# A change to a kernel

A Trainium2 kernel in raw Bass. Each change is traced through the code before it is run; then its result is given, and at the end why.

## The inputs

The reference program's inputs, by name, type and shape:

~~~text
x: float32 [8, 64, 224, 224]
L0_conv_W_id: float32 [64, 64, 3, 3]
L0_conv_b_id: float32 [64]
L0_conv_W_dl: float32 [64, 64]
L0_conv_b_dl: float32 [64]
L0_conv_W_al: float32 [64, 64]
L0_conv_b_al: float32 [64]
L0_conv_W1_low: float32 [4, 64]
L0_conv_W2_low: float32 [64, 4]
L0_conv_W_dh: float32 [192, 192]
L0_conv_b_dh: float32 [192]
L0_conv_W_ah: float32 [192, 192]
L0_conv_b_ah: float32 [192]
L0_conv_W1_high: float32 [12, 192]
L0_conv_W2_high: float32 [192, 12]
L0_conv_W_enc: float32 [64, 256, 3, 3]
L0_conv_b_enc: float32 [64]
~~~

## The kernel

This version passes the check below. Parts that the changes do not touch are left out, as marked.

~~~python
from collections import namedtuple
from contextlib import ExitStack
import numpy as np
import concourse.bass as bass
from concourse import mybir
ALU = mybir.AluOpType
ACT = mybir.ActivationFunctionType
AX = mybir.AxisListType
F32 = mybir.dt.float32
F16 = mybir.dt.float16
B, C, H, W = 8, 64, 224, 224
HW = H * W
G = 32
P = 128
HALF = H // 2
EPS = 1e-5
TAPS = 9
WP = W + 2
R = 8
# ... lines 20 to 26 stand in the diff
NSET = 6
VR = 2 * R
LB = B - 1
CR = 8
NCH = HALF // CR
PER = CR // 2
ER = 8
NE = H // ER
EH = ER + 2
CH = 4
NTILE = W // 4
# ... lines 38 to 42 left out
EN = ER * W // 2
D_EVEN_AT = 6952
# ... lines 45 to 50 left out
SX = CR * W
ROWS = HR * P
DEC_LO = [-0.07576571478927333, -0.02963552764599851, 0.49761866763201545, 0.8037387518059161,
          0.29785779560527736, -0.09921954357684722, -0.012603967262037833, 0.0322231006040427]
DEC_HI = [-0.0322231006040427, -0.012603967262037833, 0.09921954357684722, 0.29785779560527736,
# ... lines 56 to 58 left out
NK = len(MX)
NF = 7
SUM_L = float(np.sum(DEC_LO) ** 3)
SUM_H = float(np.sum(DEC_LO) ** 2 * np.sum(DEC_HI))
NG = 2 * NF
NS1 = 2 * H + NG
SUBBAND = [1, 2, 3]
Programs = namedtuple("Programs", "sync tensor scalar vector gpsimd")
Link = namedtuple("Link", "cleared einv_ready b32_in act_rows dve_rows first_split emx emax_part emax_all spread_max sx stat_in unit")
Ahead = namedtuple("Ahead", "load weights_load dummies pads norms spread build normed high full split edges root partners sets spread_rows clear first_seed conv_first conv_rest")
def input_transform():
    at = np.array([[p ** k for p in NODES] + [1.0 if k == 3 else 0.0] for k in range(4)])
    g = np.array([[p ** k for k in range(3)] for p in NODES] + [[0.0, 0.0, 1.0]])
    system = np.array([at[m] * g[:, k] for m in range(4) for k in range(3)])
    wanted = np.array([[float(j == m + k) for j in range(NI)] for m in range(4) for k in range(3)])
    b = np.linalg.lstsq(system, wanted, rcond=None)[0]
    b[np.abs(b) < 1e-12] = 0.0
    b[5] /= STEP ** 3
    return b
def constants():
# ... lines 79 to 85 left out
    low, high = circulant(DEC_LO, 4) @ level2, circulant(DEC_HI, 4) @ level2
# ... lines 87 to 90 left out
    moved = np.concatenate([low.T @ basis.T, high.T @ basis.T], axis=1)
    fh = np.concatenate([low.T[:, :HR], moved[:, :NF], high.T[:, :HR], moved[:, NF:], low.T[:, HR:], high.T[:, HR:]], axis=1)
    fw = np.zeros((H, 2, NI, NTILE))
    bt = input_transform()
    for t in range(NTILE):
        for j in range(NI):
            if 0 <= 4 * t - 1 + j < W:
                fw[:, 0, :, t] += low[4 * t - 1 + j][:, None] * bt[:, j]
                fw[:, 1, :, t] += high[4 * t - 1 + j][:, None] * bt[:, j]
# ... lines 100 to 136 left out
def conv_preact(nc, t, out):
    x = t["x"]
    scratch = nc.dram_tensor("row_filtered", (2, HALF, H, P), F32, kind="Internal").ap()
    with ExitStack() as top:
        def sb(stack, name, shape, dt=F32):
            return stack.enter_context(nc.sbuf_tensor(name, shape, dt))
        def sem(stack, name):
            return stack.enter_context(nc.semaphore(name))
        ps = top.enter_context(nc.psum_tensor("ps", [P, 8, 512], F32))
        psum = [ps[:, i, :] for i in range(8)]
        partner = sb(top, "partner", [P, 3, P])
        mv_all = sb(top, "mv_all", [P, LB, 2])
        norm_all = sb(top, "norm_all", [P, B, 2])
        w_max = sb(top, "w_max", [P, 1])
        b_id = sb(top, "b_id", [P, 1])
        big = sb(top, "big", [P, 2 * ROWS])
        early, e_map = big[:, 0:2 * SX], big[:, 2 * SX:2 * ROWS]
        rows = [big[0:HALF, k * ROWS:k * ROWS + ROWS].rearrange("w (r s c) -> w r s c", r=HR, s=2) for k in range(2)]
        pool_of = sb(top, "pool_of", [P, C * W])
        e_max = sb(top, "e_max", [P, 4])
        einv = sb(top, "einv", [P, 1])
        emx = sb(top, "emx", [P, 7])
        unit = sb(top, "unit", [P, 1])
        shift = sb(top, "shift", [P, 4])
        rows_out = [sem(top, f"rows_out{k}") for k in range(2)]
        step_in = [sem(top, f"step_in{k}") for k in range(2)]
        with ExitStack() as mid:
            images, ahead = main(nc, x, t, out, ps, psum, sb, sem, top, pool_of, early, e_map, partner, mv_all, norm_all, w_max, unit)
            shared = [sb(mid, f"shared{k}", [P, NI * 3 * C]) for k in range(2)]
# ... lines 166 to 173 left out
            assert late + 4 * C <= ROWS
            xg = [pool_of[0:HALF, GS * g:GS * g + GS].rearrange("h (a c w) -> h a c w", a=2, c=CG) for g in range(NGR)]
            at = [0]
            def carve(lanes, n, dt, pattern, **sizes):
                v = pool_of[0:lanes, at[0]:at[0] + n]
                at[0] += n
                return (v if dt is F32 else v.bitcast(dt)).rearrange(pattern, **sizes)
            s_in = [carve(HALF, 2 * CH * P, F32, "w (h r e) -> w h r e", h=2, r=CH) for k in range(2)]
            scale_row = carve(P, C, F32, "p c -> p c")
            bias_row = carve(P, 2 * C, F32, "p (s c) -> p s c", s=2)
            halo_hl = carve(HALF, 2 * P, F16, "w (h k e) -> w h k e", h=2, k=2)
            assert at[0] <= 2 * GS
            fw = carve(HALF, 2 * 2 * VW, F16, "w (h b n) -> w h b n", h=2, b=2)
            assert at[0] <= 3 * GS
            s_hl = [carve(HALF, 2 * CH * P, F16, "w (h r k e) -> w h r k e", h=2, r=CH, k=2) for k in range(2)]
            in_second = at[0] - 2 * CH * P
            halo = pool_of[0:HALF, in_second:in_second + 2 * P].rearrange("w (h r e) -> w h r e", h=2, r=1)
            assert in_second + 2 * P <= 3 * GS <= at[0]
            inside = carve(P, 3 * NTILE, F16, "p (a b n) -> p a b n", a=3, b=2)
            spot = at[0]
            assert spot == D_EVEN_AT - 4 * MN and 3 * GS <= spot <= 4 * GS - 7 * C
            ab = carve(P, 4 * MN, F32, "p (k a n) -> p k a n", k=2, a=2)
            d_even = carve(P, 2 * EH * VW, F16, "p (b r s n) -> p b r s n", b=2, r=EH, s=2)
            bw = carve(P, 2 * C, F16, "p (i e) -> p i e", i=4)
            records7 = carve(P, NREC * 6, F32, "p (n k) -> p n k", k=6)
            assert at[0] <= SMALL_AT
# ... lines 200 to 208 left out
            sx = [early[:, SX // 2 * i:SX // 2 * i + SX // 2] for i in range(4)]
# ... lines 210 to 214 left out
            with ExitStack() as pre:
                u_sum = sb(pre, "u_sum", [HALF, 2, NG, C])
                mv = sb(pre, "mv", [HALF, C, 2])
# ... lines 218 to 222 left out
                c3 = {n: placed[n] if n in placed else sb(pre, n, list(t[n].shape)) for n in names}
                first = before_maps(nc, x, t, scratch, psum, sb, sem, rows, rows_out, step_in, xg, pool_of, spot, u_sum, mv, names, c3, partner, fw, halo, s_in,
                                    s_hl, halo_hl, shared, spare, w_max, b_id, scale_row, bias_row, norm_all, u32, b32, even,
                                    inside, e_max, einv, top, d_even, bw, link)
            maps = encoder(nc, x, t, scratch, rows[1], rows_out, step_in, ps, psum, sb, sem, top, weff, u32, b32, bn, b16, shift, inside, e_max, einv, b_id, early,
                           e_map, mv_all, fw, s_in, s_hl, halo_hl, d_even, ab, bw, records7, scale_row, bias_row, ahead, link)
# ... lines 229 to 260 left out
def shifted_rows(engine, v, bias_row):
    bias = bias_row[0:HALF, :, :].rearrange("w s c -> w (s c)").unsqueeze(1)
# ... lines 263 to 266 left out
def before_maps(nc, x, t, scratch, psum, sb, sem, rows, rows_out, step_in, xg, pool_of, spot, u_sum, mv, names, c3, partner, fw, halo, s_in,
# ... lines 268 to 270 left out
    with ExitStack() as s1:
# ... lines 272 to 277 left out
        root = sb(s1, "root", [P, 1])
# ... lines 279 to 288 left out
        diag = shared[1][0:C, 0:2 * C].rearrange("p (k c) -> p k c", k=2)
# ... lines 290 to 362 left out
        after = {"mean": 3, "variance": 9, "project": 15, "weigh": 23, "squeeze": 29, "excite": 33, "bias": 39,
                 "weights0": 45, "weights1": 49, "weights2": 53, "weights3": 57}
        stage_at = {n: s for s, n in after.items()}
        small, low_bank = psum[7], psum[6]
        def sync(sp):
            def load(k):
                wc, g = k // NGR, k % NGR
                for a, b, signal in ((0, 2, pair_in), (2, CG, group_in[0])) if k == 0 else ((0, CG, group_in[g]),):
                    for hc in range(2):
                        src = x[0, g * CG + a:g * CG + b, hc * HALF:hc * HALF + HALF, wc * HALF:wc * HALF + HALF]
                        sp.dma_start(xg[g][:, hc, a:b, :], src.rearrange("c h w -> h c w")).then_inc(signal, 16)
# ... lines 374 to 387 left out
            for s in range(2):
                sp.dma_start(w32[C * s:C * s + C, :, :], t["w_id"]).then_inc(w_in, 16)
# ... lines 390 to 423 left out
            for lane in (0, 32):
                sp.dma_start(b32[lane:lane + 6, :], brow.rearrange("a k y i e -> a (k y) (i e)")).then_inc(b32_in, 16)
# ... lines 426 to 431 left out
        def tensor(pe):
# ... lines 433 to 477 left out
            def bias():
# ... lines 479 to 545 left out
        def scalar(act):
            def excite():
# ... lines 548 to 551 left out
                act.activation(was_low, c3["wa_low"][:, :], ACT.Identity, scale=sg[0:C, 0:1]).then_inc(was_ready, 1)
                act.activation(bs[0:C, 0:1], c3["ba"][0:C, 0:1], ACT.Identity, scale=sg[0:C, 0:1]).then_inc(was_ready, 1)
# ... lines 554 to 558 left out
            def bias():
                act.wait_ge(sum_ready, 6)
                act.wait_ge(brow_zero, 1)
                for j, v in enumerate((-7 / 9, 14 / 9, 2 / 9, 28 / 27)):
                    act.activation(brow[:, 0, :, j, :], s_taps, ACT.Copy, scale=v).then_inc(brow_ready, 1)
                act.wait_ge(e_done, 1)
                for j, kx, v in ((0, 0, -1.0), (3, 2, -64 / 27)):
                    for n in range(2):
                        g = psum[6 + n][0:1, 0:CUT[n + 1] - CUT[n]].rearrange("p (y x e) -> p y x e", x=3, e=C)
                        act.activation(brow[:, 1, 2 * n:2 + n, j, :], g[:, :, kx, :], ACT.Copy, scale=v).then_inc(ends_ready, 1)
# ... lines 569 to 600 left out
        def vector(dve):
# ... lines 602 to 606 left out
            def spread(pairs):
# ... lines 608 to 622 left out
            def mean():
# ... lines 624 to 629 left out
                dve.tensor_tensor(dev[:, 0, :], dev[:, 0, :], mv[:, :, 1], ALU.add).then_inc(dev_ready, 1)
                step(dve.tensor_tensor_reduce(masked[:, 0, :], gm, c3["ident"][:, :], -1.0, 0.0, ALU.mult, ALU.add,
                                              neg_m[:, 0:1]))
            def variance():
# ... lines 634 to 636 left out
                dve.tensor_tensor_reduce(masked[:, 1, :], gvar.rearrange("p g a -> p (g a)"), c3["ident"][:, :],
                                         1.0, 0.0, ALU.mult, ALU.add, lane_var[:, 0:1]).then_inc(var_ready, 1)
            def second_project():
# ... lines 640 to 648 left out
                scale, shift = norm_all[:, 0, 0:1], norm_all[:, 0, 1:2]
# ... lines 650 to 665 left out
            def weigh():
# ... lines 667 to 672 left out
                dve.tensor_tensor(y[:, :], yd[:, :], yb[:, :], ALU.add).then_inc(y_ready, 1)
# ... lines 674 to 683 left out
            def bias():
# ... lines 685 to 771 left out
        def gpsimd(pool):
# ... lines 773 to 776 left out
            pool.tensor_tensor(root[:, :], lane_var[:, :], mhalf[:, :], ALU.pow).then_inc(root_ready, 1)
# ... lines 778 to 795 left out
def encoder(nc, x, t, scratch, rows_last, rows_out, step_in, ps, psum, sb, sem, top, weff, u32, b32, bn, b16, shift, inside, e_max, einv, b_id, early, e_map,
            mv_all,
            fw, s_in, s_hl, halo_hl, d_even, ab, bw, records, scale_row, bias_row, ahead, link):
    cleared, einv_ready, b32_in, act_rows, dve_rows, first_split, emx, _, _, spread_max, sx, stat_in, unit = link
    with ExitStack() as s4:
        d = [d_even, sb(s4, "d_odd", [P, 2, EH, 2, VW], F16)]
# ... lines 802 to 819 left out
        conv_done = sem(top, "conv_done")
# ... lines 821 to 827 left out
        map_done = sem(top, "map_done")
# ... lines 829 to 848 left out
        def part_of(n):
            v = e_map[:, n * EN:(n + 1) * EN] if n < NE else early[:, (n - NE) * EN:(n - NE + 1) * EN]
# ... lines 851 to 856 left out
        def sync(sp):
            def load(u):
                if u == HALF // CH - 1:
                    sp.wait_ge(rows_out[1], 80)
                sp.wait_ge(s_split, u - 3)
                for wc in range(2):
                    sp.dma_start(s_in[u % 2][:, wc, 0:rows_of(u), :].rearrange("w r e -> w (r e)"),
                                 scratch[wc, :, CH * u + 1:CH * u + 1 + rows_of(u), :].rearrange("w r e -> w (r e)"))\
                      .then_inc(step_in[u % 2], 16)
# ... lines 866 to 879 left out
            for u in (4, 5):
                load(u)
# ... lines 882 to 884 left out
            for step in range(NE):
                for i in range(CPS):
                    if i in (1, CPS - 1) and 2 * step + 6 + i // 2 // 3 < NU:
                        load(2 * step + 6 + i // 2 // 3)
# ... lines 889 to 891 left out
                    write(step + 1)
            sp.wait_ge(gen_done, tile_of(NE - 2, ER - 1))
            sp.wait_ge(aggregated, LB)
            ahead.weights_load(sp)
            for k in range(2):
# ... lines 897 to 902 stand in the diff
                if tile in (0, 1, 1 + CH):
                    pe.wait_ge(first_split, 1 + (tile + CH - 1) // CH)
                if tile == 1:
                    pe.wait_ge(act_rows, 5 * C // 2)
                    pe.wait_ge(dve_rows, 3 * C // 2)
# ... lines 908 to 938 left out
            def conv(step, bank, pair):
                n = step % 2
                for place, i in enumerate(pair):
# ... lines 942 to 944 left out
                    for k, (a, b, sw, ky) in enumerate(pieces):
                        if step == 0 and place == 0 and k == 0:
                            pe.wait_ge(cleared, 3)
                            pe.wait_ge(weights_high, PAIRS.index(pair) + 1)
                        if step == 0 and place == 0 and k == 12:
                            pe.wait_ge(weights_low, PAIRS.index(pair) + 1)
# ... lines 951 to 964 left out
            for step in range(NE):
# ... lines 966 to 976 left out
                if step == NE - 1:
                    pe.wait_ge(pads_set, 1)
                    ahead.clear(pe, d[1][:, 0, 2, :, :].rearrange("p s w -> p (s w)"), range(4))
                    ahead.spread_rows(pe)
# ... lines 981 to 983 left out
                if step == NE - 2:
                    pe.wait_ge(aggregated, LB)
                    ahead.partners(pe)
# ... lines 987 to 989 left out
                conv(step, 6, (3, 4)).then_inc(conv_done, 1)
                if step:
                    pe.wait_ge(z_done, step)
                conv(step, 4, (0, 5)).then_inc(conv_done, 1)
            ahead.conv_first(pe)
            pe.wait_ge(ab_done, NE)
            pe.wait_ge(z_done, NE)
            ahead.conv_rest(pe)
        def scalar(act):
# ... lines 999 to 1007 left out
            def put(step):
# ... lines 1009 to 1012 left out
                for k in range(4):
                    ins = act.activation(o[:, k, :], z_of(step)[:, k, :], ACT.Identity, scale=e_max[:, k:k + 1], bias=b_id[:, 0:1])
                ins.then_inc(map_done, 1)
            def scale(step):
# ... lines 1017 to 1024 left out
                for k in (3, 1, 2):
                    ins = act.activation(side[:, k, :], ab[:, k % 2, 1, :], ACT.Identity, scale=2.0 ** k, bias=shift[:, k:k + 1])
                ins.then_inc(scaled, 1)
            def positive(step):
                act.wait_ge(z_done, step + 1)
                act.activation(side_of(step), z_of(step), ACT.Relu, scale=99.0).then_inc(pos_done, 1)
            def copy_second(step):
                act.wait_ge(conv_done, 2 * step + 1)
# ... lines 1033 to 1036 left out
                act.activation(ab[:, 1, :, :], ps[:, 5:7, MN:2 * MN], ACT.Identity, bias=shift[:, 0:1]).then_inc(second_copied, 1)
            def high_weights(g):
                act.activation(of_nodes(weff[0], g), of_nodes(u32, g), ACT.Identity, scale=einv[:, 0:1]).then_inc(weights_high, 1)
            def full_weights(g):
                act.activation(of_nodes(u32, g), of_nodes(u32, g), ACT.Identity, scale=einv[:, 0:1]).then_inc(weights_full, 1)
            def bias():
                act.wait_ge(cleared, 3)
                act.activation(bw[0:6, :, :].rearrange("p i e -> p (i e)"), b32[0:6, :], ACT.Identity, scale=einv[0:6, 0:1])
                act.activation(b16[32:38, :], b32[32:38, :], ACT.Identity, scale=einv[32:38, 0:1])
                act.activation(bn[0:38, :], b32[0:38, :], ACT.Identity, scale=einv[0:38, 0:1]).then_inc(bias_high, 1)
            def inner_bias():
                act.wait_ge(bias_summed, 1)
                for k, v in enumerate((1 / 2, 17 / 6, -13 / 18, 371 / 54)):
                    act.activation(shift[:, k:k + 1], psum[7][:, P:P + 1], ACT.Copy, scale=v * 9 / 14).then_inc(shift_set, 1)
            def between(tile):
                if tile == 2:
                    act.wait_ge(einv_ready, 1)
                if tile == 10:
                    bias()
                if tile in (2, 7, 13):
                    high_weights((2, 7, 13).index(tile))
# ... lines 1058 to 1064 left out
            for step in range(NE):
                m = (step + 1) % 2
                if step:
                    act.wait_ge(conv_done, 2 * step)
# ... lines 1069 to 1096 left out
                if step == 0:
                    split_hi(5)
                    for k in range(4):
                        act.activation(e_max[:, k:k + 1], emx[:, 6:7], ACT.Copy, scale=0.01 * STEP ** k).then_inc(e_max_set, 1)
                if step == NE - 1:
                    ahead.high(act, 1)
                    scale(step)
                    ahead.full(act, 1)
# ... lines 1105 to 1108 left out
            act.wait_ge(map_done, NE)
        def vector(dve):
# ... lines 1111 to 1115 left out
            def stat(j):
# ... lines 1117 to 1123 left out
                ins = dve.bn_stats(records[:, 2 * (k % CHN) + i, :], sx[k % 4][:, i * NT:i * NT + NT])
# ... lines 1125 to 1129 left out
            def pairs(step):
                dve.wait_ge(second_copied, step + 1)
                dve.tensor_tensor(ab[:, 0, :, :], ps[:, 5:7, 0:MN], ab[:, 1, :, :], ALU.add)
                ins = dve.tensor_tensor(ab[:, 1, :, :], ps[:, 5:7, 0:MN], ab[:, 1, :, :], ALU.subtract)
                ins.then_inc(ab_done, 1)
            def outer(step):
                dve.wait_ge(z_part, step + 1)
                dve.wait_ge(conv_done, 2 * step + 2)
                z = z_of(step)
                dve.tensor_tensor(z[:, 0, :], psum[4][:, 0:MN], z[:, 0, :], ALU.add)
                dve.tensor_tensor(z[:, 3, :], psum[4][:, MN:2 * MN], z[:, 3, :], ALU.add).then_inc(z_done, 1)
            ahead.dummies(dve)
            for k in range(FIRST):
                lo(k, 0, 1 + k)
            for step in range(NE):
                m = (step + 1) % 2
                if step and step + 1 < NE:
                    dve.wait_ge(conv_done, 2 * step)
# ... lines 1148 to 1157 left out
                if step == NE - 1:
                    outer(step - 1)
                    dve.wait_ge(conv_done, 2 * NE - 2)
                    dve.wait_ge(carried, NE - 1)
                    dve.wait_ge(stat_used, NCK)
                    ahead.spread(dve)
                    ahead.pads(dve)
                    ahead.build(dve)
                    ahead.split(dve, 0)
# ... lines 1167 to 1169 left out
                if step == NE - 2:
                    ahead.norms(dve)
# ... lines 1172 to 1175 left out
            ahead.split(dve, 1)
            outer(NE - 1)
        def gpsimd(pool):
# ... lines 1179 to 1195 left out
            def inner(step):
# ... lines 1197 to 1204 left out
                pool.tensor_tensor(z[:, 0, :], ab[:, 0, 0, :], ab[:, 0, 1, :], ALU.add)
                pool.wait_ge(scaled, step + 1)
                for k in (3, 1, 2):
                    ins = pool.tensor_tensor(z[:, k, :], side[:, k, :], ab[:, k % 2, 0, :], ALU.add)
                ins.then_inc(z_part, 1)
            def both_rows(step):
                pool.wait_ge(map_done, step + 1)
                if step % NB in MINIMAL:
                    rows = e_map[:, step * EN:(step + 1) * EN].rearrange("p (g q w) -> p g q w", g=2, q=2)
                    pool.tensor_tensor(rows[:, :, 1, :], rows[:, :, 1, :], rows[:, :, 0, :], ALU.add).then_inc(map_summed, 1)
            def leaky(step):
                pool.wait_ge(pos_done, step + 1)
                pool.tensor_tensor(z_of(step), z_of(step), side_of(step), ALU.add).then_inc(leaky_done, 1)
# ... lines 1218 to 1233 left out
            for step in range(NE):
# ... lines 1235 to 1250 left out
                if step == NE - 2:
                    pool.wait_ge(gen_done, tile_of(NE - 2, ER - 1))
                    pool.wait_ge(stat_used, NCK)
                    pool.wait_ge(leaky_done, step)
                    ahead.edges(pool)
                    ahead.root(pool)
                    ahead.sets(pool)
            inner(NE - 1)
            leaky(NE - 1)
            both_rows(NE - 2)
            both_rows(NE - 1)
        return Programs(sync, tensor, scalar, vector, gpsimd)
def main(nc, x, t, out, ps, psum, sb, sem, top, pool_of, early, e_map, partner, mv_all, norm_all, w_max, unit):
# ... lines 1264 to 1270 stand in the diff
            return tail[:, late[0] - n:late[0]]
        def f16_rows(v, rows):
            return v.bitcast(F16).rearrange("p (r w) -> p r w", r=rows)
        def pooled(at, n):
            return pool_of[:, at:at + n]
        def weights_of(v):
            return v.bitcast(F16).rearrange("p (h s k e) -> p h s k e", h=2, s=NSET, k=3)
        AT_HI0 = D_EVEN_AT
        AT_W0 = AT_HI0 + 3 * HI_N
# ... lines 1280 to 1303 stand in the diff
        small = [SMALL_AT]
        def tiny(n):
            small[0] += n
            assert small[0] <= C * W
            return pool_of[:, small[0] - n:small[0]]
        quad = tiny(8 * LB).rearrange("p (a j k) -> p a j k", a=4, k=2)
        gsum = tiny(2 * LB).rearrange("p (k j) -> p k j", k=2)
        gmean, gvar, half7, root = [tiny(LB) for _ in range(4)]
        dev, dev2 = [tiny(4 * LB).rearrange("p (a j) -> p a j", a=4) for _ in range(2)]
        newt = tiny(2 * LB).rearrange("p (k j) -> p k j", k=2)
        x_in = [sem(top, f"x_in{i}") for i in range(XS)]
        weights_in = sem(top, "weights_in")
# ... lines 1316 to 1326 left out
        sums_split = sem(top, "sums_split")
# ... lines 1328 to 1334 left out
        twice_ready = sem(top, "twice_ready")
        m1_done = sem(top, "m1_done")
        b_seeded = sem(top, "b_seeded")
# ... lines 1338 to 1341 left out
        stored = [sem(top, f"stored{i}") for i in range(2)]
        partners_done = sem(top, "partners_done5")
        chain = sem(top, "chain")
        var_ready = sem(top, "var_ready5")
        root_ready = sem(top, "root_ready5")
        normed = sem(top, "normed")
        sets_made = sem(top, "sets_made")
        rows_spread = sem(top, "rows_spread")
        building = sem(top, "building")
        built = sem(top, "built")
        TOP, BOTTOM = 0, NB - 1
        up, dn = slice(0, C), slice(C, P)
        ND, NW = B * len(DIRECT), B * len(MINIMAL)
        def direct(j):
            return divmod(j, len(DIRECT))[0], DIRECT[j % len(DIRECT)]
        def minimal(j):
            return divmod(j, len(MINIMAL))[0], MINIMAL[j % len(MINIMAL)]
        def place_d(j):
            return 2 * j - 1 if j else 0
        def place_w(j):
            return min(2 * j + 2, ND + NW - 1)
        def band_at(k):
            return minimal(k // 2 - 1 + k % 2) if k == ND + NW - 1 or k and k % 2 == 0 else direct((k + 1) // 2)
        def fill_of(i, b):
            if b == TOP:
                return 2 * i if i else 1
            return 2 * i + 3 if i < B - 1 else 2 * B
        def load(sp, k):
            if k >= ND + NW:
                return
            i, b = band_at(k)
            if k >= XS:
                sp.wait_ge(split_done, k - XS + 1)
            for s in (1, 0):
                lo_row, hi_row = 0, RH
                if b == TOP and s == 0:
                    lo_row = 1
                if b == BOTTOM and s == 1:
                    hi_row = RH - 1
                row0 = HALF * s + R * b - 1
                sp.dma_start(xs[k % XS][C * s:C * s + C, lo_row * W:hi_row * W],
                             x[i, :, row0 + lo_row:row0 + hi_row, :].rearrange("c h w -> c (h w)")).then_inc(x_in[k % XS], 16)
        def landed(engine, k):
# ... lines 1385 to 1391 stand in the diff
        def high(act, j):
            i, b = direct(j)
            k = place_d(j)
            landed(act, k)
            if b == TOP:
# ... lines 1397 to 1399 left out
            act.activation(x_hi[j % 2][:, :, 1:1 + W], xs[k % XS].rearrange("p (r w) -> p r w", w=W), ACT.Identity,
                           scale=norm_all[:, i, 0:1], bias=norm_all[:, i, 1:2]).then_inc(hi_ready, 1)
        def full(act, j):
            i, b = direct(j)
            v = xs[place_d(j) % XS]
            act.activation(v, v, ACT.Identity, scale=norm_all[:, i, 0:1], bias=norm_all[:, i, 1:2]).then_inc(full_ready, 1)
        def split(dve, j):
            i, b = direct(j)
# ... lines 1408 to 1410 left out
            ins = dve.tensor_tensor(x_lo[p][:, :, 1:1 + W], xs[place_d(j) % XS].rearrange("p (r w) -> p r w", w=W),
                                    x_hi[p][:, :, 1:1 + W], ALU.subtract)
            if b == TOP:
# ... lines 1414 to 1416 left out
                ins = dve.memset(x_lo[p][up, 0, :], 0.0)
            ins.then_inc(split_done, 1)
        def seed_direct(act, j, g):
            i, b = direct(j)
            if j:
                act.wait_ge(g_read, 2 * j - 1 + g)
            act.activation(g_bank[g], e_rows[:, :, b, g, :, :].rearrange("p r q w -> p r (q w)"), ACT.Identity,
                           scale=lane(r_out, i), bias=lane(mean_r, i)).then_inc(g_seeded, 1)
        def first_seed(act):
# ... lines 1426 to 1428 left out
        def pads(dve):
            for p in range(2):
                for buf in (x_hi[p], x_lo[p]):
                    dve.memset(buf[:, :, 0:1], 0.0)
                    dve.memset(buf[:, :, WP - 1:WP], 0.0).then_inc(pads_set, 1)
        def dummies(dve):
            dve.memset(half7, -0.5).then_inc(dummies_set, 1)
        def norms(dve):
# ... lines 1437 to 1445 left out
            step(dve.tensor_reduce(gsum[:, 0, :], quad[:, :, :, 0].rearrange("p a j -> p j a"), AX.X, ALU.add))
# ... lines 1447 to 1451 left out
            step(dve.tensor_tensor(dev[:, :, :], dev2[:, :, :], quad[:, :, :, 1], ALU.add))
            step(dve.tensor_reduce(gsum[:, 1, :], dev[:, :, :].rearrange("p a j -> p j a"), AX.X, ALU.add))
            dve.tensor_scalar(gvar[:, :], gsum[:, 1, :], 0.25, EPS, ALU.mult, ALU.add).then_inc(var_ready, 1)
            dve.wait_ge(root_ready, 1)
            step(dve.tensor_tensor(newt[:, 0, :], root[:, :], root[:, :], ALU.mult))
            step(dve.tensor_tensor(newt[:, 1, :], newt[:, 0, :], gvar[:, :], ALU.mult))
            step(dve.tensor_scalar(newt[:, 0, :], newt[:, 1, :], -0.5, 1.5, ALU.mult, ALU.add))
            step(dve.tensor_tensor(norm_all[:, 1:B, 0], root[:, :], newt[:, 0, :], ALU.mult))
            step(dve.scalar_tensor_tensor(norm_all[:, 1:B, 1], gmean[:, :], -1.0, norm_all[:, 1:B, 0], ALU.mult, ALU.mult))
# ... lines 1461 to 1467 left out
            dve.tensor_scalar(mean_r2, mean_r, 2.0, None, ALU.mult)
            dve.tensor_scalar(v_half, v_one, 0.5, None, ALU.mult)
            dve.tensor_scalar(v_neg, v_one, -0.5, None, ALU.mult)
            dve.wait_ge(weights_in, 48)
            for i in range(B):
                ins = dve.tensor_scalar(diag[:, i, :], ident[0:C, :], r_out[0:C, i:i + 1], None, ALU.mult)
            ins.then_inc(normed, 1)
        def partners(pe):
# ... lines 1476 to 1479 left out
        def spread_rows(pe):
            pe.wait_ge(normed, 1)
            pe.matmul(psum[7][:, 0:B * C], unit[0:C, 0:1].broadcast_to((C, P)), diag.rearrange("p i e -> p (i e)"), start=True, stop=True)\
              .then_inc(rows_spread, 1)
        def spread(dve):
            dve.wait_ge(rows_spread, 1)
            dve.tensor_copy(r_rows.rearrange("p i e -> p (i e)"), psum[7][:, 0:B * C]).then_inc(building, 1)
        def sets(pool):
            count = [0]
            def step(ins):
                count[0] += 1
# ... lines 1491 to 1497 stand in the diff
            step(pool.tensor_tensor(of(4), of(3), of(1), ALU.subtract))
            step(pool.tensor_tensor(of(3), of(3), of(1), ALU.add))
            step(pool.tensor_scalar(of(4), of(4), 0.5, None, ALU.mult))
# ... lines 1501 to 1512 stand in the diff
                ins = dve.scalar_tensor_tensor(v[:, s, 1, :], ident, lane(a, i), v[:, s, 1, :], ALU.mult, ALU.add)
            ins.then_inc(building, 1)
            dve.wait_ge(building, n + 2)
            hi, lo = [wt[i % 2][:, k, 3 * h:3 * h + 3, :, :].rearrange("p s k e -> p (s k e)") for k in range(2)]
            w32 = v.rearrange("p s k e -> p (s k e)")
            dve.tensor_copy(hi, w32).then_inc(building, 1)
            dve.wait_ge(building, n + 3)
            dve.tensor_tensor(lo, w32, hi, ALU.subtract).then_inc(building, 1)
            dve.wait_ge(building, n + 4)
            dve.sem_inc(building, 1)
        def build(dve):
            for h in range(2):
                build_part(dve, 0, h)
        def clear(pe, data, banks):
            for k in banks:
                mm = pe.matmul(psum[k][:, 0:NT], data[:, 0:P], data[:, 0:NT], start=True, stop=True)
            mm.then_inc(banks_set, 1)
        def product(pe, i, s, v, rows_of, bank, last):
            for kx in range(3):
                for h, u in ((0, 0), (1, 0), (0, 1)):
                    for r in range(2):
                        lanes = slice(C * r, C * r + C)
                        for k in range(2):
                            mm = pe.matmul(psum[bank + r][C * k:C * k + C, 0:NT], wt[i % 2][lanes, h, s, kx, :],
                                           v[u][lanes, rows_of(k), kx:kx + W], start=False, stop=last and kx == 2 and u == 1, skip_group_check=True)
            return mm
        def row(pe, j, g, ky):
            i, b = direct(j)
            return product(pe, i, ky, (x_hi[j % 2], x_lo[j % 2]), lambda k: slice(4 * k + 2 * g + ky, 4 * k + 2 * g + ky + 2), 2 * g, ky == 2)
        def first_direct(pe, j):
            pe.wait_ge(split_done, place_d(j) + 1)
            pe.wait_ge(g_seeded, 2 * j + 1)
            if direct(j)[1] == TOP:
                pe.wait_ge(building, 10 * direct(j)[0] + 11)
# ... lines 1547 to 1557 left out
        def product_m2(pe, j):
            pe.wait_ge(sums_split, j + 1)
            pe.wait_ge(a_seeded, j + 1)
            sums_product(pe, j, 4, lambda k: slice(12 + 2 * k, 14 + 2 * k)).then_inc(m2_done, 1)
        def product_m1(pe, j):
            pe.wait_ge(twice_ready, j + 1)
            sums_product(pe, j, 3, lambda k: slice(8 + 2 * k, 10 + 2 * k)).then_inc(m1_done, 1)
        def product_m0(pe, j):
            pe.wait_ge(b_seeded, j + 1)
# ... lines 1567 to 1570 left out
        def conv_first(pe):
# ... lines 1572 to 1574 left out
        def conv_rest(pe):
            clear(pe, x_hi[0].rearrange("p r w -> p (r w)"), range(4, 8))
            last_direct(pe, 0)
        def edges(pool):
            pool.memset(xs[0][up, 0:W], 0.0).then_inc(filled, 1)
        def root_of(pool):
            pool.wait_ge(dummies_set, 1)
            pool.wait_ge(var_ready, 1)
            pool.tensor_tensor(root, gvar, half7, ALU.pow).then_inc(root_ready, 1)
        def sync(sp):
            def store(i, b, p):
                for s in range(2):
                    for k in range(2):
                        row0 = HALF * s + R * b + 4 * k
                        sp.dma_start(out[i, :, row0:row0 + 4, :].rearrange("c h w -> c (h w)"),
                                     stage[p][C * k:C * k + C, s, :, :].rearrange("c g n -> c (g n)")).then_inc(stored[p], 16)
            def store_direct(j):
                sp.wait_ge(g_read, 2 * j + 2)
                store(*direct(j), 0)
            def store_minimal(j):
# ... lines 1595 to 1608 stand in the diff
        def scalar(act):
            def diffs_high(j):
                i, b = minimal(j)
                act.wait_ge(diffs_ready, j + 1)
                if j:
                    act.wait_ge(odd_done, j)
                act.activation(v_hi[:, 0:R, 1:1 + W], xs[place_w(j) % XS][:, 0:R * W].rearrange("p (r w) -> p r w", w=W), ACT.Identity,
                               scale=norm_all[:, i, 0:1]).then_inc(diffs_hi, 1)
            def sums_high(j):
                i, b = minimal(j)
                act.wait_ge(sums_ready, j + 1)
                if j:
                    act.wait_ge(m1_done, j)
                act.activation(v_hi[:, R:VR, 1:1 + W], sums.rearrange("p (r w) -> p r w", w=W), ACT.Identity,
                               scale=norm_all[:, i, 0:1]).then_inc(sums_hi, 1)
            def double(j):
                i, b = minimal(j)
# ... lines 1626 to 1632 stand in the diff
                if j:
                    act.wait_ge(stored[1], 64 * j)
                act.activation(stage[1][:, :, :, 0:W], a_bank.rearrange("p r (g w) -> p r g w", g=2), ACT.Identity,
                               scale=lane(m_out, i)).then_inc(even_read, 1)
            def seed_minimal(j):
                i, b = minimal(j)
                if j:
                    act.wait_ge(even_read, j)
                act.activation(a_bank.rearrange("p r (g w) -> p r g w", g=2), e_rows[:, :, b, :, 0, :], ACT.Identity,
                               scale=lane(r_out, i), bias=lane(mean_r, i)).then_inc(a_seeded, 1)
            act.wait_ge(banks_set, 2)
            for q in range(-1, NW):
                if q >= 0:
                    diffs_high(q)
                if q >= 0 and q + 2 < ND:
                    high(act, q + 2)
                if q >= 0:
                    double(q)
                if q >= 0 and q + 2 < ND:
                    full(act, q + 2)
                if q + 2 < ND:
                    seed_direct(act, q + 2, 0)
                if q + 1 < NW:
                    sums_high(q + 1)
                if q >= 0:
                    even_rows(q)
                if q + 1 < NW:
                    seed_minimal(q + 1)
                if q + 2 < ND:
                    seed_direct(act, q + 2, 1)
        def vector(dve):
# ... lines 1664 to 1669 stand in the diff
                v = xs[k % XS].rearrange("p (r w) -> p r w", w=W)
                odd, even = v[:, 1:R:2, :], v[:, 2:R + 1:2, :]
                half = [sums[:, CH * W * h:CH * W * h + CH * W].rearrange("p (r w) -> p r w", w=W) for h in range(2)]
                dve.scalar_tensor_tensor(half[0], odd, lane(neg_two, i), even, ALU.add, ALU.add)
                dve.tensor_tensor(half[1], even, odd, ALU.subtract).then_inc(sums_ready, 1)
            def differences(j):
                v = xs[place_w(j) % XS]
                dve.wait_ge(sums_ready, j + 1)
                dve.tensor_tensor(v[:, 0:R * W], v[:, 0:R * W], v[:, 2 * W:RH * W], ALU.subtract).then_inc(diffs_ready, 1)
            def sums_low(j):
                i, b = minimal(j)
                dve.wait_ge(sums_hi, j + 1)
                dve.scalar_tensor_tensor(v_lo[:, R:VR, 1:1 + W], sums.rearrange("p (r w) -> p r w", w=W), norm_all[:, i, 0:1],
                                         v_hi[:, R:VR, 1:1 + W], ALU.mult, ALU.subtract).then_inc(sums_split, 1)
            def diffs_low(j):
                i, b = minimal(j)
                dve.wait_ge(diffs_hi, j + 1)
                dve.scalar_tensor_tensor(v_lo[:, 0:R, 1:1 + W], xs[place_w(j) % XS][:, 0:R * W].rearrange("p (r w) -> p r w", w=W),
                                         norm_all[:, i, 0:1], v_hi[:, 0:R, 1:1 + W], ALU.mult, ALU.subtract).then_inc(split_done, 1)
            def read_direct(j, g):
                i, b = direct(j)
                if j:
                    dve.wait_ge(stored[0], 64 * j)
                dve.wait_ge(g_done, 2 * j + g + 1)
                dve.tensor_scalar(stage[0][:, :, g, :], g_bank[g], lane(m_out, i), None, ALU.mult).then_inc(g_read, 1)
            def seed_odd(j):
                dve.wait_ge(m1_done, j + 1)
# ... lines 1697 to 1708 stand in the diff
            dve.wait_ge(banks_set, 2)
# ... lines 1710 to 1722 stand in the diff
                    split(dve, q + 2)
                if q >= 0:
                    seed_odd(q)
                if q + 1 < NW:
                    differences(q + 1)
                    sums_low(q + 1)
                if q + 1 < ND:
                    read_direct(q + 1, 1)
            odd_rows(NW - 1)
        def tensor(pe):
            pe.wait_ge(v_pads_set, 4)
            for q in range(NW):
                j = q + 1
                if j < ND:
                    first_direct(pe, j)
                product_m2(pe, q)
                if j < ND:
                    middle_direct(pe, j)
                product_m1(pe, q)
                if j < ND:
# ... lines 1743 to 1745 left out
        def gpsimd(pool):
# ... lines 1747 to 1749 left out
            def fill_top(i):
                k = place_d(len(DIRECT) * i)
                pool.wait_ge(split_done, k - XS + 1)
                pool.memset(xs[k % XS][up, 0:W], 0.0).then_inc(filled, 1)
            def fill_bottom(i):
                k = place_w(len(MINIMAL) * i + len(MINIMAL) - 1)
                pool.wait_ge(split_done, k - XS + 1)
                pool.tensor_copy(xs[k % XS][dn, (RH - 1) * W:RH * W], mean[dn, i:i + 1].broadcast_to((C, W))).then_inc(filled, 1)
            for i in range(B):
                if i + 1 < B:
                    fill_top(i + 1)
                fill_bottom(i)
        ahead = Ahead(load=load, weights_load=weights_load, dummies=dummies, pads=pads, norms=norms, spread=spread, build=build,
                      normed=lambda act: act.wait_ge(normed, 1), high=high, full=full, split=split, edges=edges, root=root_of, partners=partners,
                      sets=sets, spread_rows=spread_rows, clear=clear, first_seed=first_seed, conv_first=conv_first, conv_rest=conv_rest)
        return Programs(sync, tensor, scalar, vector, gpsimd), ahead
def kernel(**inputs):
    import concourse.bacc as bacc
    from concourse.bass_utils import run_bass_kernel_spmd
    a = {k.replace("L0_conv_", ""): np.asarray(v) for k, v in inputs.items()}
    r1 = C // 16
    def columns(low, high):
        m = np.zeros((96, 3), np.float32)
        m[:C, 0], m[:, 1], m[:, 2] = low, high[:96], high[96:]
        return m
    enc = a["W_enc"].transpose(1, 2, 3, 0).reshape(4 * C, TAPS * C)
    arrays = dict(
        constants(),
        x=a["x"],
        w_id=a["W_id"].transpose(1, 2, 3, 0).reshape(C, TAPS, C),
# ... lines 1780 to 1798 left out
    out = nc.dram_tensor("out", (B, C, H, W), F32, kind="ExternalOutput").ap()
# ... lines 1800 to 1802 left out
~~~

## The check

Each version is built for the chip and then run in the instruction-level simulator with its race detector on. The run must end, and the outputs must be finite and agree with the reference within bounds. A version can fail by a data race, a semaphore race, a deadlock, NaN or inf, wrong values, a read of memory that it has not written, or a refusal by the build. The simulator fills memory that was never written with NaN and refuses most reads of bytes that still belong to an earlier tile.

## Change 1, to the kernel above

~~~diff
--- before.py
+++ after.py
@@ -20,7 +20,7 @@
 NB = HALF // R
 RH = R + 2
 NT = 2 * W
-XS = 3
+XS = 4
 NREC = HALF // 2
 MINIMAL = (2, 4, 6, 8, 10, 12, 13)
 DIRECT = tuple(b for b in range(NB) if b not in MINIMAL)
@@ -897,6 +897,8 @@
                 ahead.load(sp, k)
             sp.wait_ge(conv_done, 2 * NE)
             ahead.load(sp, 2)
+            sp.wait_ge(map_done, NE)
+            ahead.load(sp, 3)
         def tensor(pe):
             def gen(tile, lhs):
                 k = tile if tile < FIRST else (tile - FIRST) % ER
@@ -1264,7 +1266,7 @@
     HI_N, V_N = RH * WP // 2, VR * WP // 2
     SET_N, TMP_N = NSET * 3 * C, NSET * 3 * C // 2
     with ExitStack() as s5:
-        tail = sb(s5, "tail", [P, RH * W + 4 * NT * 2 + V_N + SET_N + TMP_N])
+        tail = sb(s5, "tail", [P, RH * W + 4 * NT * 2 + V_N + SET_N + SET_N // 2])
         late = [0]
         def carve(n):
             late[0] += n
@@ -1280,24 +1282,23 @@
         AT_R = AT_W0 + SET_N
         AT_S = AT_R + B * C
         assert AT_S + 2 * CH * W <= SMALL_AT - NREC * 6
-        xs = [pooled(0, RH * W), pooled(RH * W, RH * W), carve(RH * W)]
-        base = pooled(2 * RH * W, SET_N).rearrange("p (s k e) -> p s k e", s=NSET, k=3)
-        twice = pooled(2 * RH * W + SET_N, 4 * W).rearrange("p (r n) -> p r n", r=2)
-        assert 2 * RH * W + SET_N + 4 * W <= D_EVEN_AT
+        xs = [pooled(0, RH * W), pooled(RH * W, RH * W), carve(RH * W), pooled(2 * RH * W, RH * W)]
+        assert 3 * RH * W <= D_EVEN_AT
         x_hi = [f16_rows(pooled(AT_HI0, HI_N), RH), f16_rows(pooled(AT_HI0 + 2 * HI_N, HI_N), RH)]
-        x_lo = [f16_rows(pooled(AT_HI0 + HI_N, HI_N), RH), f16_rows(early[:, RH * W:RH * W + HI_N], RH)]
+        x_lo = [f16_rows(pooled(AT_HI0 + HI_N, HI_N), RH), f16_rows(early[:, V_N:V_N + HI_N], RH)]
         sums = pooled(AT_S, 2 * CH * W)
-        first_made = sums[:, 0:TMP_N].rearrange("p (s k e) -> p s k e", s=NSET // 2, k=3)
+        made = sums[:, 0:TMP_N].rearrange("p (s k e) -> p s k e", s=NSET // 2, k=3)
         lanes_of = pooled(SMALL_AT - NREC * 6, C + 10 * B)
         ident = lanes_of[:, 0:C]
         inv, m_out, r_out, v_one, v_half, v_neg, neg_two, mean, mean_r, mean_r2 = [lanes_of[:, C + B * k:C + B * k + B] for k in range(10)]
-        diag = early[0:C, RH * W:RH * W + B * C].rearrange("p (i e) -> p i e", i=B)
+        diag = early[0:C, V_N:V_N + B * C].rearrange("p (i e) -> p i e", i=B)
         r_rows = pooled(AT_R, B * C).rearrange("p (i e) -> p i e", i=B)
         v_hi = f16_rows(early[:, 0:V_N], VR)
         stage = [carve(4 * NT).rearrange("p (s g n) -> p s g n", s=2, g=2) for k in range(2)]
         v_lo = f16_rows(carve(V_N), VR)
         wt = [weights_of(pooled(AT_W0, SET_N)), weights_of(carve(SET_N))]
-        made = carve(TMP_N).rearrange("p (s k e) -> p s k e", s=NSET // 2, k=3)
+        base = [v.rearrange("p (s k e) -> p s k e", s=NSET // 2, k=3) for v in (early[:, V_N + HI_N:V_N + HI_N + TMP_N], carve(TMP_N))]
+        twice = stage[1][:, :, :, W:NT]
         e_rows = e_map[:, 0:NE * EN].rearrange("p (r b g q w) -> p r b g q w", r=2, b=NB, g=2, q=2)
         g_bank = [ps[:, 2 * g:2 * g + 2, 0:NT] for g in range(2)]
         a_bank, b_bank = ps[:, 4:6, 0:NT], ps[:, 6:8, 0:NT]
@@ -1385,7 +1386,7 @@
             engine.wait_ge(x_in[k % XS], 32 * (k // XS) + 32)
         def weights_load(sp):
             for s in range(2):
-                sp.dma_start(base[C * s:C * s + C, 0:3, :, :].rearrange("p s k e -> p (s k) e"), t["w_id"]).then_inc(weights_in, 16)
+                sp.dma_start(base[0][C * s:C * s + C, :, :, :].rearrange("p s k e -> p (s k) e"), t["w_id"]).then_inc(weights_in, 16)
             sp.dma_start(ident, t["ident"]).then_inc(weights_in, 16)
         def lane(v, i):
             return v[:, i:i + 1]
@@ -1491,7 +1492,7 @@
                 ins.then_inc(sets_made, 1)
                 pool.wait_ge(sets_made, count[0])
             def of(s):
-                return base[:, s, :, :].rearrange("p k e -> p (k e)")
+                return base[s // 3][:, s % 3, :, :].rearrange("p k e -> p (k e)")
             pool.wait_ge(weights_in, 48)
             step(pool.tensor_scalar(of(5), of(2), -1.0, None, ALU.mult))
             step(pool.tensor_tensor(of(3), of(0), of(2), ALU.add))
@@ -1501,12 +1502,12 @@
             step(pool.tensor_scalar(of(3), of(3), 0.5, None, ALU.mult))
         def build_part(dve, i, h):
             n = 10 * i + 1 + 5 * h
-            v = made if i else first_made
+            v = made
             flat = v.rearrange("p s k e -> p (s k) e")
             if i == 0 and h == 0:
                 dve.wait_ge(sets_made, 6)
             dve.wait_ge(building, n)
-            dve.tensor_tensor(flat, base[:, 3 * h:3 * h + 3, :, :].rearrange("p s k e -> p (s k) e"),
+            dve.tensor_tensor(flat, base[h].rearrange("p s k e -> p (s k) e"),
                               r_rows[:, i, :].unsqueeze(1).broadcast_to((P, 9, C)), ALU.mult).then_inc(building, 1)
             dve.wait_ge(building, n + 1)
             for s, a in (((1, v_one),), ((0, v_half), (1, v_neg)))[h]:
@@ -1595,14 +1596,14 @@
                 sp.wait_ge(even_read, j + 1)
                 sp.wait_ge(odd_read, 2 * j + 2)
                 store(*minimal(j), 1)
-            load(sp, 3)
-            load(sp, 4)
+            load(sp, XS)
+            load(sp, XS + 1)
             for q in range(NW):
                 store_direct(q)
                 if q:
                     store_minimal(q - 1)
-                load(sp, 2 * q + 5)
-                load(sp, 2 * q + 6)
+                load(sp, 2 * q + XS + 2)
+                load(sp, 2 * q + XS + 3)
             store_minimal(NW - 1)
             for p in range(2):
                 sp.wait_ge(stored[p], 64 * ND)
@@ -1626,7 +1627,8 @@
                 act.wait_ge(m2_done, j + 1)
                 if j:
                     act.wait_ge(b_seeded, j)
-                act.activation(twice, a_bank, ACT.Identity, scale=-2.0, bias=lane(mean_r2, i)).then_inc(twice_ready, 1)
+                    act.wait_ge(stored[1], 64 * j)
+                act.activation(twice, a_bank.rearrange("p r (g w) -> p r g w", g=2), ACT.Identity, scale=-2.0, bias=lane(mean_r2, i)).then_inc(twice_ready, 1)
             def even_rows(j):
                 i, b = minimal(j)
                 act.wait_ge(even_done, j + 1)
@@ -1664,6 +1666,8 @@
             def neighbour_sums(j):
                 i, b = minimal(j)
                 k = place_w(j)
+                if j:
+                    dve.wait_ge(sums_split, j)
                 landed(dve, k)
                 if b == BOTTOM:
                     dve.wait_ge(filled, fill_of(i, b))
@@ -1697,12 +1701,11 @@
                 dve.wait_ge(twice_ready, j + 1)
                 if j:
                     dve.wait_ge(odd_read, 2 * j)
-                dve.tensor_tensor(b_bank, a_bank, twice, ALU.add).then_inc(b_seeded, 1)
+                dve.tensor_tensor(b_bank.rearrange("p r (g w) -> p r g w", g=2), a_bank.rearrange("p r (g w) -> p r g w", g=2), twice, ALU.add).then_inc(b_seeded, 1)
             def odd_rows(j):
                 i, b = minimal(j)
                 dve.wait_ge(odd_done, j + 1)
-                if j:
-                    dve.wait_ge(stored[1], 64 * j)
+                dve.wait_ge(b_seeded, j + 1)
                 for r in range(2):
                     dve.scalar_tensor_tensor(stage[1][:, r, :, W:NT], b_bank[:, r, :].rearrange("p (g w) -> p g w", g=2), lane(m_out, i),
                                              e_rows[:, r, b, :, 1, :], ALU.mult, ALU.add).then_inc(odd_read, 1)
@@ -1710,13 +1713,14 @@
             for q in range(-1, NW):
                 if q > 0:
                     odd_rows(q - 1)
+                i, b = direct(q + 1) if q + 1 < ND else (B, 0)
+                if i + 1 < B and b in DIRECT[2:4]:
+                    dve.wait_ge(sums_split, q + 1)
+                    build_part(dve, i + 1, DIRECT.index(b) - 2)
+                if q + 1 < NW:
+                    neighbour_sums(q + 1)
                 if q >= 0:
                     diffs_low(q)
-                if q + 1 < NW:
-                    neighbour_sums(q + 1)
-                i, b = direct(q + 1) if q + 1 < ND else (B, 0)
-                if i + 1 < B and b in DIRECT[2:4]:
-                    build_part(dve, i + 1, DIRECT.index(b) - 2)
                 if q + 1 < ND:
                     read_direct(q + 1, 0)
                 if q >= 0 and q + 2 < ND:
~~~

### Trace

1. The hunks, in order.
- `XS = 4`: a fourth input slot and a fourth `x_in` semaphore. Every `k % XS`, `k // XS` and `k - XS + 1` changes.
- Encoder sync: waits `map_done >= NE`, then `load(sp, 3)`.
- `tail`: the last term is respelled as `SET_N // 2`.
- Layout: `xs[3]` at `pool_of[4480:6720]`; `x_lo[1]` and `diag` start at `early[V_N]`; `base` is two halves, one in `early` and one in `tail`; `twice` is the odd half of `stage[1]`; `made` is always in `sums`.
- `weights_load`, `of`, `build_part`: new `base` indexing, `v = made`.
- Main sync: loads renumbered from `XS`.
- `double`: waits `stored[1]`, 4-D view. `neighbour_sums`: waits `sums_split`. `seed_odd`: 4-D views. `odd_rows`: waits `b_seeded`, no longer `stored[1]`.
- Vector loop: build, then neighbour sums, then `diffs_low`.

2. Sizes. RH=10, W=224, V_N=16·226/2=1808, HI_N=1130, SET_N=1152, TMP_N=576. The tail carves 2240+1792+1792+1808+1152+576 give the declared total, unchanged. `xs[3]` ends at 6720, at most 6952, so its assert holds. In `early` (3584 words): `v_hi` 0..1808, `x_lo[1]` 1808..2938, `base[0]` 2938..3514. These are disjoint and fit.

3. Does `split_done` still count slots in order? The slot sequence is 0:d0, 1:d1, 2:w0, 3:d2, 4:w1, up to 109:d55, 110:w54, 111:w55. Increments come from `split(0)`, `split(1)`, then per trip `diffs_low(q)` (k=2q+2) and `split(q+2)` (k=2q+3). That order is retained. Load k waits for `k-3`, which means slot k-4 is finished. For a direct slot `split` is the last reader, after `high` and `full`; for a minimal slot `diffs_low` is. Reuse is safe.

4. Can `neighbour_sums(q+1)` ahead of `diffs_low(q)` starve? It needs k=2q+4, whose load waits `split_done >= 2q+1`. Before `diffs_low(q)` the count is 2q+2. At q=54 it needs k=111, hence 108, and 110 are done. The load is issued in sync trip q-1 as `2(q-1)+6`. That trip needs `g_read` 2q, reached in vector trip q-2, and `odd_read` 2q-2, reached in trip q-1. No cycle. `x_in[3]` receives 28 loads, 896, and k=111 waits 32·27+32=896.

5. Fills. `fill_bottom(i)` uses k=14i+14 and waits `split_done` 14i+11; the consumer at q=7i+5 has 14i+12 behind it. `fill_top(i+1)` has k=14i+13, waiting 14i+10. For i=7, k is 111 and the wait 108. Totals in `filled` stay 1+7+8=16. Closed.

6. Does `load(3)` land on live data? `xs[3]` covers former `base` and `twice` places, and part of `ab`. With `spot == D_EVEN_AT - 4 * MN` and `4 * MN` equal to EN=896 words, `ab` starts at 6056. Pool reads of `ab` in `inner(NE-1)` precede `z_part`; DVE `outer` waits `z_part` and gives `z_done`; Relu, `leaky` and `put` follow, giving `map_done` NE. ACT's reads of `ab` in `scale` precede `scaled`, which the pool waits on. PE readers of the other tiles there are covered by `conv_done >= 2 * NE`. The new wait on `map_done` closes this, and nothing in the encoder waits for load 3.

7. `base[0]` in `early` during the encoder: can a statistics chunk or a late map part still be there? `sx[3]` is 2688..3584; `aggregated >= LB` precedes the weights DMA, and the aggregates need all `bn_stats` results. The lines that increment it are left out. `part_of(NE+2)` and `part_of(NE+3)` are 1792..3584. `z_of` and `side_of` are left out, but the old layout had `diag` at 2240..2752, written in step NE-2 and live into step NE-1, and `x_lo[1]` at 2240..3370, written before `outer(NE-1)`. Both cut into those two parts, so the last steps cannot keep live maps there. The new start, 1808, is above 1792, the end of part NE+1. Overlap of `diag` with `x_lo[1]` closes by `ahead.spread(dve)`, which waits `rows_spread` before `pads`.

8. `base` contents. The DMA writes all three rows of `base[0]`, shape [64, 9, 64] after the rearrange. `of(3..5)` is `base[1][0..2]`, written by the pool before the `sets_made` 6 that `build_part(0, 0)` awaits. `base[h]` matches the former `3h:3h+3`. Later writers of `early` in main are `v_hi` and `x_lo[1]`, both below 2938, so `base[0]` lasts for all eight images.

9. `made` inside `sums` for images 1..7. At q=7i+1 the vector loop waits `sums_split >= q+1`; `sums_low(q)` ran in trip q-1, and it waited `sums_hi`, so ACT's read is also over. `build_part` ends with `wait_ge(building, n + 4)` after `lo` is written, so its reads are done before `neighbour_sums(q+1)` overwrites. For image 0 the same waits precede the main loop. The new wait in `neighbour_sums` covers ordinary trips.

10. The build now runs earlier in the trip: may PE still read `wt[(i+1) % 2]` for image i-1? Its last minimal band is j=7i-1. `odd_rows(q-1)` with q-1=7i has already waited `odd_done` 7i+1, a whole PE trip later. The Trainium skill states that matmuls complete in program order. Closed.

11. `twice` inside `stage[1]`. For band j: ACT writes after `stored[1] >= 64*j` (4 DMAs of 16 per store, so exactly the first j stores); `seed_odd(j)` reads after `twice_ready`; `odd_rows(j)` writes after `b_seeded >= j+1`; the store reads after `odd_read`. The removed `stored[1]` wait on DVE is inherited through `twice_ready`. `even_rows` keeps its own and touches only `0:W`.

12. Does the wait in `double(j)` close a cycle? Store j-1 is in sync trip j, behind `store_direct(j)` (`g_read` 2j+2, vector trip j-1) and loads up to k=2j+5 (`split_done` 2j+2, vector trip j-1). It also needs `odd_read` 2j from `odd_rows(j-1)`, first in vector trip j, which needs PE trip j-1 and `seed_odd(j-1)`. None needs `double(j)`. At j=55 the direct read is j=55 in trip 54, so the last trip also runs.

13. Operands. `double` reads PSUM and writes SBUF on ACT. `seed_odd` has one PSUM input, one SBUF input and a PSUM fp32 output; all three views are [P, 2, 2, 224]. The Trainium skill allows one PSUM tensor input on VectorE, and this is within it.

14. Weighing. The riskiest accesses are `twice` in `stage[1]`, closed by the `stored[1]` and `b_seeded` waits, and `base[0]` in `early`, closed by `aggregated` and by the old places of `diag` and `x_lo[1]`. Only left-out lines around `part_of` and the statistics leave residual doubt, as a race. The forecast is a pass.

Verdict before the run: it passes the check (chance of passing: 86 in 100).

### Result

The version failed with a data race.

~~~text
RaceCondition: Single-core race (core 0)
READ(d_odd) without proper synchronization with prior op WRITE(tail) which is Pool instruction #336, but this READ is only synchronized with Pool instructions through #330.
Prior Instruction I-41227 :  PL TensorScalarPtr wait:S[sets_made]>=5 out=[dt.float32@tail_set+8784:[[9360, 128], [1, 192]]] in=[dt.float32@tail_set+8784:[[9360, 128], [1, 192]], 0.5] op0=AluOpType.mult reverse0=False op1=AluOpType.bypass reverse1=False apply_transpose=False is_tensor_scalar_addr=False is_scalar_tensor_tensor=False is_tensor_tensor_scan=False negate_second_output=False  update:S[sets_made]++1
Current Instruction I-13175 :  PE Matmult out=[dt.float32@ps_set+264704:[[4096, 64], [1, 224]]] in=[dt.float16@d_odd_set+11144:[[13440, 128], [672, 4], [1, 56]], dt.float16@shared0_set+1472:[[2304, 128], [1, 64]]] start_tensor_calc=False stop_tensor_calc=False tile_size=(128, 64) tile_position=(0, 64) 
~~~

## Trying a fix

The message's write is Pool's last `sets` instruction: `of(3)` at tail words 8784 to 8975, the new `base[1]` (2240+1792+1792+1808+1152=8784). Its read is a PE matmul over `d_odd`. `main` returns before `encoder` allocates `d_odd`, so the two tensors share bytes. Pool runs `ahead.sets` at step NE-2, but `conv(NE-1, ...)` uses `d[1]` until `conv_done` reaches 2*NE. The old tail piece there, `made`, was first written for image 1. Carving `base[1]` from `tail` set the fault off. Image 0 needs these rows earlier, so delaying Pool could stall `build`. A repair makes them in their old place, inside `xs[3]`, copies them to `tail` after the encoder's matmuls, and holds load 3 until then. Carving `base[1]` before `wt[1]` keeps the copy inside `d_odd`'s bytes.

~~~diff
--- before.py
+++ after.py
@@ -899,5 +899,4 @@
             ahead.load(sp, 2)
             sp.wait_ge(map_done, NE)
-            ahead.load(sp, 3)
         def tensor(pe):
             def gen(tile, lhs):
@@ -1297,6 +1296,7 @@
         stage = [carve(4 * NT).rearrange("p (s g n) -> p s g n", s=2, g=2) for k in range(2)]
         v_lo = f16_rows(carve(V_N), VR)
+        base = [v.rearrange("p (s k e) -> p s k e", s=NSET // 2, k=3)
+                for v in (early[:, V_N + HI_N:V_N + HI_N + TMP_N], carve(TMP_N), xs[3][:, TMP_N:2 * TMP_N])]
         wt = [weights_of(pooled(AT_W0, SET_N)), weights_of(carve(SET_N))]
-        base = [v.rearrange("p (s k e) -> p s k e", s=NSET // 2, k=3) for v in (early[:, V_N + HI_N:V_N + HI_N + TMP_N], carve(TMP_N))]
         twice = stage[1][:, :, :, W:NT]
         e_rows = e_map[:, 0:NE * EN].rearrange("p (r b g q w) -> p r b g q w", r=2, b=NB, g=2, q=2)
@@ -1493,5 +1493,5 @@
                 pool.wait_ge(sets_made, count[0])
             def of(s):
-                return base[s // 3][:, s % 3, :, :].rearrange("p k e -> p (k e)")
+                return base[2 * (s // 3)][:, s % 3, :, :].rearrange("p k e -> p (k e)")
             pool.wait_ge(weights_in, 48)
             step(pool.tensor_scalar(of(5), of(2), -1.0, None, ALU.mult))
@@ -1508,5 +1508,5 @@
                 dve.wait_ge(sets_made, 6)
             dve.wait_ge(building, n)
-            dve.tensor_tensor(flat, base[h].rearrange("p s k e -> p (s k) e"),
+            dve.tensor_tensor(flat, base[h if i else 2 * h].rearrange("p s k e -> p (s k) e"),
                               r_rows[:, i, :].unsqueeze(1).broadcast_to((P, 9, C)), ALU.mult).then_inc(building, 1)
             dve.wait_ge(building, n + 1)
@@ -1597,4 +1597,6 @@
                 sp.wait_ge(odd_read, 2 * j + 2)
                 store(*minimal(j), 1)
+            sp.wait_ge(sets_made, 7)
+            load(sp, 3)
             load(sp, XS)
             load(sp, XS + 1)
@@ -1711,4 +1713,6 @@
                                              e_rows[:, r, b, :, 1, :], ALU.mult, ALU.add).then_inc(odd_read, 1)
             dve.wait_ge(banks_set, 2)
+            dve.tensor_copy(base[1], base[2]).then_inc(sets_made, 1)
+            dve.wait_ge(sets_made, 7)
             for q in range(-1, NW):
                 if q > 0:
~~~

Pool again writes only words free at NE-2 before the change. The copy follows `banks_set` 2, whose second clear stands behind every encoder matmul. `sets_made` ends at 7, and its last increment follows the counted six. Load 3 keeps its `map_done` wait and nothing before the copy needs it, so no cycle appears. Tail size is unchanged. The remaining risk is a hidden race of `base[0]` in `early` with map parts whose lines are left out. Chance of passing: 77 in 100.

The patched version passed the check.

The run confirms the staged rows, the copy behind `banks_set` 2 and the order of load 3 after it; it was not made on a chip. The patch cures the fault and keeps all four input slots. It gives up the early issue of load 3, which now also waits for the second clear and the copy; `map_done` at NE had already put it behind `z_done` at NE. Loads 4 and 5 stand behind it in the sync program. Carving `base[1]` before `wt[1]` was not tested alone. No other printed place needs mending.

## Why change 1 failed

The deciding rule is in the code: `tail` belongs to `s5`, which closes when `main` returns, so a value that is written to it during the encoder and is needed afterwards has to wait for the last read or write of those bytes through what `encoder` allocates there. Before the change, `base` stood in `pool_of`, outside those bytes.

The hazard exists on a chip too, where Pool can overwrite `d_odd` values that PE has still to read: the Trainium skill ("Trainium Architecture — The Big Picture") says that engines run in parallel and that unsynchronized access to the same memory is a real hazard.

The trace in hindsight. Step 8 stopped short. Its words "`of(3..5)` is `base[1][0..2]`, written by the pool before the `sets_made` 6" are true, but it checked who writes the bytes before `build_part`, not who still reads them. Of `tail`, step 2 checked only that the total was unchanged, and step 7 asked about live encoder data for `base[0]` alone.

A printed sign was `sp.wait_ge(conv_done, 2 * NE)` in front of `ahead.load(sp, 2)`, which fills `xs[2]`, itself in `tail`. The pool block at step NE-2 has no such wait, and the patched version supplies the order with the copy behind `banks_set` 2.

Step 14 is therefore wrong: it ranked `base[0]` and `twice`, left `base[1]` out, and said that only left-out lines around `part_of` and the statistics left doubt.

To carry over. When a change moves a buffer into a tensor whose `ExitStack` has closed before later allocations, find which later tensor reuses those bytes, and check that each value which must outlast that tensor is written only after the last read or write of the shared bytes through it.
